# Zero-filling the per-chunk expert row buffers in DRAM before the token scatter, with the ordering around it

A Trainium2 kernel in raw Bass, reviewed for correctness before it was run.

## The reference

~~~python
import numpy as np
import jax
import jax.numpy as jnp
def _softmax(x, axis=-1):
    return jax.nn.softmax(x, axis=axis)
def _gelu(x):
    return jax.nn.gelu(x, approximate=True)
def _silu(x):
    return jax.nn.silu(x)
def _sigmoid(x):
    return jax.nn.sigmoid(x)
def _layernorm(x, axis=-1, eps=1e-05):
    m = jnp.mean(x, axis=axis, keepdims=True)
    v = jnp.var(x, axis=axis, keepdims=True)
    return (x - m) / jnp.sqrt(v + eps)
def _scatter_add(tgt, idx, src, axis=0):
    return tgt.at[idx].add(src)
def _segment_sum(src, seg, n):
    return jax.ops.segment_sum(src, seg, n)
kernel_name = 'mk_seq_postln_d1_jaxref_r8_513749'
def setup_inputs(seed: int=0):
    np.random.seed(seed)
    _w = jnp.asarray
    def _L0_attn_setup():
        import jax, jax.numpy as jnp
        import numpy as np
        import math
        FEATURE_DIM = 128
        NUM_HEADS = 16
        HEAD_SIZE = FEATURE_DIM // NUM_HEADS
        key = jax.random.key(seed)
        ks = jax.random.split(key, 5)
        B, T, C = (4, 256, FEATURE_DIM)
        scale = 1.0 / math.sqrt(C)
        x = jax.random.normal(ks[0], (B, T, C), dtype=jnp.float32)
        W_qkv = jax.random.uniform(ks[1], (3 * C, C), jnp.float32, -scale, scale)
        b_qkv = jax.random.uniform(ks[2], (3 * C,), jnp.float32, -scale, scale)
        W_out = jax.random.uniform(ks[3], (C, C), jnp.float32, -scale, scale)
        b_out = jax.random.uniform(ks[4], (C,), jnp.float32, -scale, scale)
        return {'x': x, 'W_qkv': W_qkv, 'b_qkv': b_qkv, 'W_out': W_out, 'b_out': b_out}
    _L0_attn_in = _L0_attn_setup()
    def _L0_ffn_setup():
        import jax, jax.numpy as jnp
        import numpy as np
        NUM_EXPERTS = 8
        TOP_K = 2
        ROUTE_SCALE = 1.0
        DIM = 128
        HID = 128
        B, S = (2, 512)
        key = jax.random.key(seed)
        ks = jax.random.split(key, 9)
        sc = 0.05
        return {'x': jax.random.normal(ks[0], (B, S, DIM), dtype=jnp.float32), 'gate_w': jax.random.normal(ks[1], (NUM_EXPERTS, DIM), dtype=jnp.float32) * sc, 'w1': jax.random.normal(ks[2], (NUM_EXPERTS, HID, DIM), dtype=jnp.float32) * sc, 'w2': jax.random.normal(ks[3], (NUM_EXPERTS, DIM, HID), dtype=jnp.float32) * sc, 'w3': jax.random.normal(ks[4], (NUM_EXPERTS, HID, DIM), dtype=jnp.float32) * sc, 'sw1': jax.random.normal(ks[5], (HID, DIM), dtype=jnp.float32) * sc, 'sw2': jax.random.normal(ks[6], (DIM, HID), dtype=jnp.float32) * sc, 'sw3': jax.random.normal(ks[7], (HID, DIM), dtype=jnp.float32) * sc, 'expert_bias': jnp.zeros((NUM_EXPERTS,), dtype=jnp.float32)}
    _L0_ffn_in = _L0_ffn_setup()
    _d = {'L0_attn_x': _L0_attn_in['x'], 'L0_attn_W_qkv': _L0_attn_in['W_qkv'], 'L0_attn_b_qkv': _L0_attn_in['b_qkv'], 'L0_attn_W_out': _L0_attn_in['W_out'], 'L0_attn_b_out': _L0_attn_in['b_out'], 'L0_ffn_gate_w': _L0_ffn_in['gate_w'], 'L0_ffn_w1': _L0_ffn_in['w1'], 'L0_ffn_w2': _L0_ffn_in['w2'], 'L0_ffn_w3': _L0_ffn_in['w3'], 'L0_ffn_sw1': _L0_ffn_in['sw1'], 'L0_ffn_sw2': _L0_ffn_in['sw2'], 'L0_ffn_sw3': _L0_ffn_in['sw3'], 'L0_ffn_expert_bias': _L0_ffn_in['expert_bias']}
    _x0 = _d['L0_attn_x']
    _d['L0_attn_x'] = jax.random.normal(jax.random.fold_in(jax.random.key(seed), 1), (32, 256, 128), dtype=_x0.dtype)
    del _x0
    return _d
def reference(L0_attn_x, L0_attn_W_qkv, L0_attn_b_qkv, L0_attn_W_out, L0_attn_b_out, L0_ffn_gate_w, L0_ffn_w1, L0_ffn_w2, L0_ffn_w3, L0_ffn_sw1, L0_ffn_sw2, L0_ffn_sw3, L0_ffn_expert_bias):
    def _L0_attn_ref(x, W_qkv, b_qkv, W_out, b_out):
        import jax, jax.numpy as jnp
        import numpy as np
        import math
        FEATURE_DIM = 128
        NUM_HEADS = 16
        HEAD_SIZE = FEATURE_DIM // NUM_HEADS
        B, T, C = x.shape
        H, hs = (NUM_HEADS, HEAD_SIZE)
        qkv = x @ W_qkv.T + b_qkv
        qkv = qkv.reshape(B, T, H, 3 * hs)
        q = qkv[..., :hs]
        k = qkv[..., hs:2 * hs]
        v = qkv[..., 2 * hs:]
        att = jnp.einsum('bthd,bshd->bhts', q, k) / math.sqrt(hs)
        att_prob = jax.nn.softmax(att, axis=-1)
        att_v = jnp.einsum('bhts,bshd->bthd', att_prob, v)
        att_v = att_v.reshape(B, T, C)
        return att_v @ W_out.T + b_out
    def _L0_ffn_ref(x, gate_w, w1, w2, w3, sw1, sw2, sw3, expert_bias):
        import jax, jax.numpy as jnp
        import numpy as np
        NUM_EXPERTS = 8
        TOP_K = 2
        ROUTE_SCALE = 1.0
        DIM = 128
        HID = 128
        B, S = (2, 512)
        bs, slen, dim = x.shape
        xf = x.reshape(-1, dim)
        scores = jax.nn.sigmoid((xf @ gate_w.T).astype(jnp.float32))
        _, sel = jax.lax.top_k(scores + expert_bias[None, :], TOP_K)
        top_scores = jnp.take_along_axis(scores, sel, axis=1) * ROUTE_SCALE
        flat_sel = sel.reshape(-1)
        order = jnp.argsort(flat_sel, stable=True)
        scores_sorted = top_scores.reshape(-1)[order]
        tok_idx = order // TOP_K
        expert_ids = flat_sel[order]
        routed = xf[tok_idx]
        routed = (routed.astype(jnp.float32) * scores_sorted[:, None]).astype(x.dtype)
        out_r = jnp.zeros_like(routed)
        for e in range(NUM_EXPERTS):
            m = (expert_ids == e)[:, None]
            h = jax.nn.silu(routed @ w1[e].T) * (routed @ w3[e].T)
            out_r = out_r + jnp.where(m, h @ w2[e].T, jnp.zeros((), routed.dtype))
        shared = jax.nn.silu(xf @ sw1.T) * (xf @ sw3.T) @ sw2.T
        out_r = (out_r.astype(jnp.float32) * scores_sorted[:, None]).astype(x.dtype)
        out = shared.at[tok_idx].add(out_r)
        return out.reshape(bs, slen, dim)
    x = L0_attn_x
    x = _layernorm(x + _L0_attn_ref(x, L0_attn_W_qkv, L0_attn_b_qkv, L0_attn_W_out, L0_attn_b_out), axis=-1)
    x = _layernorm(x + _L0_ffn_ref(x, L0_ffn_gate_w, L0_ffn_w1, L0_ffn_w2, L0_ffn_w3, L0_ffn_sw1, L0_ffn_sw2, L0_ffn_sw3, L0_ffn_expert_bias), axis=-1)
    return x
_drawn_inputs = setup_inputs
def setup_inputs(seed=0):
    import zlib
    import numpy as np
    out = dict(_drawn_inputs(seed))
    spreads = {'L0_ffn_expert_bias': (0.0, 0.31)}
    factors = {'L0_ffn_gate_w': 2.791}
    for name, (base, spread) in spreads.items():
        noise = np.random.default_rng([zlib.crc32(name.encode()), seed]).standard_normal(out[name].shape)
        drawn = base * np.exp(spread * noise) if base else spread * noise
        out[name] = jnp.asarray(drawn.astype(out[name].dtype))
    for name, factor in factors.items():
        out[name] = (out[name] * factor).astype(out[name].dtype)
    return out
~~~

## The kernel before

This version produced NaN or inf:

~~~text
NonfiniteError: rows_dram0 has 1452 nan elements, 2.1484375%
~~~

Parts that the change does not touch are left out, as marked.

~~~python
from contextlib import ExitStack
import numpy as np
import concourse.bass as bass
from concourse import mybir
ALU = mybir.AluOpType
ACT = mybir.ActivationFunctionType
AX_X = mybir.AxisListType.X
F32 = mybir.dt.float32
BF16 = mybir.dt.bfloat16
F32R = mybir.dt.float32r
P = 128
RING = 4
PARTS = 3
QPART = (0, 0, 0, 1, 1, 2)
KPART = (0, 1, 2, 0, 1, 0)
TWO_ONES = float(np.array([0x3F803F80], np.uint32).view(np.float32)[0])
HALF = 64
class Batch:
    def __init__(self, i, c, batches):
        self.i, self.c = i, c
        self.n = i * RING + c
        self.ring = c % RING
# ... lines 23 to 32 left out
def attention_moe_layer(nc, x, xT, wqT, wkT, wvT, bq, bk, bv, woT, bo, gateT, ebias, rank, w1T, w3T, w2T, out):
    C, N = xT.shape
    B = 32
    T = N // B
    NT = T // P
    D = 8
    H = C // D
    E = gateT.shape[1]
    TILES = N // P
    SCALE = float(D) ** -0.5
    EPS = 1e-5
    G = 512
    GT = G // P
    GROUPS = N // G
    ROW = C + 4
    WIDE = 3 * C
    NC = len(QPART)
    ROWS = NC * D
    PAIRS = H // 2
    assert C == P and H == 16 and NT == 2 and ROWS + 2 <= HALF
    with ExitStack() as ctx:
        def sb(name, shape, dt=F32):
            return ctx.enter_context(nc.sbuf_tensor(name, shape, dt))
        def sem(name):
            return ctx.enter_context(nc.semaphore(name))
        q_parts_dram = nc.dram_tensor("q_parts_dram", [RING, H, D, NC, T], BF16, kind="Internal").ap()
        k_parts_dram = nc.dram_tensor("k_parts_dram", [RING, H, D, NC, T], BF16, kind="Internal").ap()
        class Chunk:
            def __init__(self, c, first, batches, quads_before):
                self.c, self.first, self.last = c, first, first + batches - 1
                self.t0, self.n = first * NT, batches * NT
                self.k0, self.quads = quads_before, -(-(2 * self.n + E - 1) // 4)
                self.groups = range(self.t0 // GT, (self.t0 + self.n) // GT)
                self.rows_dram = nc.dram_tensor(f"rows_dram{c}", [self.quads * 4 * P, ROW], F32, kind="Internal").ap()
                self.y_dram = nc.dram_tensor(f"y_dram{c}", [self.quads * 4 * P, C], F32, kind="Internal").ap()
        chunks = []
        for batches in (6, 8, 8, 6, 4):
            before = chunks[-1] if chunks else None
            chunks.append(Chunk(len(chunks), before.last + 1 if before else 0, batches, before.k0 + before.quads if before else 0))
        assert chunks[-1].last == B - 1 and all(c.first % 2 == 0 for c in chunks)
        QUADS = chunks[-1].k0 + chunks[-1].quads
        MOST = max(c.n for c in chunks)
        def chunk_of_quad(k):
            return next(c for c in chunks if c.k0 <= k < c.k0 + c.quads)
        def chunk_of_group(g):
            return next(c for c in chunks if g in c.groups)
        wq_sb, wk_sb, wv_sb, wo_sb = (sb(n, [P, C]) for n in ("wq_sb", "wk_sb", "wv_sb", "wo_sb"))
        bq_sb, bk_sb, bqs = sb("bq_sb", [P, 1]), sb("bk_sb", [P, 1]), sb("bqs", [P, 1])
# ... lines 81 to 112 left out
        banks = [ctx.enter_context(nc.psum_tensor(f"bank{n}", [P, 512], F32)) for n in range(8)]
        max_ps, score_ps, av_ps, misc = banks[0:3], banks[3:6], banks[6], banks[7]
        left, right = misc[:, 0:T], misc[:, T:2 * T]
        W = 2 * D + 2
# ... lines 117 to 144 left out
        MAX_BANK, MAX_BACK = three_banks(3)
        EXP_BANK, EXP_BACK = three_banks(9)
# ... lines 147 to 151 left out
        PE_YK, PE_VQ, PE_TOK, PE_BACK = 0, 2, 4, 6
        DVE_RES, DVE_STATS, DVE_AGGR, DVE_TOK = 1, 2, 4, 9
        ACT_K, ACT_ATT, ACT_V, ACT_Q, ACT_NORM, ACT_ATTC, ACT_X1T = 2, 4, 5, 6, 9, 13, 14
        CONSTANTS = 11
        ROUTE_SLOT, ACT_ROUTE, ROUTE_STEPS = 4, 1, 26
        route_ps = misc[:, 344:360]
        assert (2 * NT - 1) * 4 * W + P <= 344 and 360 <= 3 * P - NT * E
        def routed_in(s):
            return next((c for c in chunks if c.last + ROUTE_SLOT == s and s < B + 3), None)
        def steps(c, n):
            return c.c * ROUTE_STEPS + n
        exps, biased, equal = (sb(n, [P, MOST, E]) for n in ("exps", "biased", "equal"))
        best = sb("best", [P, MOST])
        chosen, pos_score = sb("chosen", [P, 2 * MOST * E]), sb("pos_score", [P, 2 * MOST * E])
        picked = sb("picked", [P, 4 * MOST * E])
        used = sb("used", [P, E * MOST])
        counts = sb("counts", [P, E * MOST], BF16)
        carry = {n: sb(f"carry{n}", [P, E, n]) for n in sorted({c.n for c in chunks})}
        less, before_row, all_rows = sb("less", [P, E]), sb("before_row", [P, P], BF16), sb("all_rows", [P, P], BF16)
        padded, ends, offset = sb("padded", [P, E]), sb("ends", [P, E + 1]), sb("offset", [P, E])
        slot_score = sb("slot_score", [P, 4 * TILES])
        slots_of = sb("slots_of", [P, 2 * TILES], mybir.dt.uint32)
        SUBS = 4 * max(c.quads for c in chunks)
        sub_int, sub_start = sb("sub_int", [1, SUBS], mybir.dt.int32), sb("sub_start", [1, SUBS])
        passed, passed_sum = sb("passed", [1, SUBS, E - 1]), sb("passed_sum", [1, SUBS])
        expert_of = sb("expert_of", [1, 4 * QUADS], mybir.dt.int32)
        exp_logits, route_step, counts_mm = sem("exp_logits"), sem("route_step"), sem("counts_mm")
        tables_set, carry_set = sem("tables_set"), sem("carry_set")
        score_put = sem("score_put")
        rows_out = [[sem(f"rows_out{c.c}_{choice}") for choice in range(2)] for c in chunks]
        def scores_of(c, choice):
            first = 4 * c.t0 + (2 + choice) * c.n
            return slot_score[:, first:first + c.n]
        def slot_column(c, choice, i):
            first = 2 * c.t0 + choice * c.n + i
            return slots_of[:, first:first + 1]
        def scatter_plan():
            queue, plan = [], {}
            for s in range(-4, B + 3):
                for c in chunks[:-1]:
                    if s == c.last + ROUTE_SLOT + 1:
                        queue += [(c, choice, i) for choice in range(2) for i in range(c.n)]
                for place in range(2):
                    many = 2 if s < B - 4 else 4
                    plan[s, place], queue = queue[:many], queue[many:]
            return plan, queue + [(chunks[-1], choice, i) for choice in range(2) for i in range(chunks[-1].n)]
        SCATTERS, LAST_SCATTERS = scatter_plan()
        def slots(engine, body):
            for s in range(-4, B + 3):
                body(Slot(0, s))
        XQ, GY = 3, 8
        LOAD_AT = (B, B, B)
        xq = [sb(f"xq{r}", [P, 4, ROW]) for r in range(XQ)]
        xT_q, silu, hid, hidT, y_q = ([probs[2 * n + r][:].rearrange("p j t -> p (j t)") for r in range(2)] for n in range(5))
        act_s, hid_s = (probs[n][:].rearrange("p j t -> p (j t)") for n in (10, 11))
        y_out = [probs[n][:].rearrange("p j t -> p (j t)").rearrange("p (a c) -> p a c", c=C) for n in (12, 13, 14)]
        YO = len(y_out)
        gathered = [stack[:].rearrange("p h t -> p (h t)").bitcast(F32).rearrange("p (a c) -> p a c", c=C) for stack in q_stack + k_stack]
        s_hi, s_lo = sb("s_hi", [P, G], F32R), sb("s_lo", [P, G], F32R)
        wall_up, wall_down = wall[:].rearrange("p e c -> p (e c)"), wall[:].rearrange("p e c -> p (e c)")[:, 2 * C:]
        stats2, mv2 = sb("stats2", [P, TILES, 6]), sb("mv2", [P, TILES, 2])
        var_eps2, rstd2, shift2 = (sb(n, [P, TILES]) for n in ("var_eps2", "rstd2", "shift2"))
        xT_ps, up_ps, hidT_ps, y_ps, sT_ps, s1_ps, s3_ps = banks[0], banks[1:3], banks[3], banks[4], banks[5], banks[6], banks[7]
        xq_in = [sem(f"xq_in{r}") for r in range(XQ)]
        xT_T, xT_set, up_mm, silu_set, hid_set, hid_T, hidT_set, down_mm, yq_set = (
            sem(n) for n in ("xT_T", "xT_set", "up_mm", "silu_set", "hid_set", "hid_T", "hidT_set", "down_mm", "yq_set"))
        y_kept = [sem(f"y_kept{r}") for r in range(2)]
        w_hi_set, w_lo_set = sem("w_hi_set"), sem("w_lo_set")
        s_T, s_hi_set, s_lo_set, s_up, act_s_set, hid_s_set, s_down, base_set = (
            sem(n) for n in ("s_T", "s_hi_set", "s_lo_set", "s_up", "act_s_set", "hid_s_set", "s_down", "base_set"))
        gather_in = [sem(f"gather_in{r}") for r in range(GY)]
        combined, stats2_set, mv2_set, eps2_set, rstd2_set, shift2_set, norm_set = (
            sem(n) for n in ("combined", "stats2_set", "mv2_set", "eps2_set", "rstd2_set", "shift2_set", "norm_set"))
        out_sent = [sem(f"out_sent{r}") for r in range(YO)]
        SHARED_AT = [12 + (11 * g) // 5 for g in range(GROUPS)]
        COMBINE_AT = (15, 17, 19, 22, 24, 26, 28, 32, 34, 36, 38, 40, 42, 49, 51, 53)
        LAST_STEP = COMBINE_AT[-1] + 3
        NORM_AT = []
        for g in range(GROUPS):
            c = chunk_of_group(g)
            after = COMBINE_AT[chunks[c.c + 1].groups[0]] if c.c + 1 < len(chunks) else COMBINE_AT[c.groups[-1]] + 2
            NORM_AT.append(after + 1 + c.groups.index(g) if c.c + 1 < len(chunks) else after)
        def shared_in(k, piece):
            return [g for g in range(GROUPS) if SHARED_AT[g] + piece == k]
        def combined_in(k, part):
            return [g for g in range(GROUPS) if COMBINE_AT[g] + part == k]
        def normed_in(k):
            return [g for g in range(GROUPS) if NORM_AT[g] == k]
        def kept(c, r):
            return 16 * len([k for k in range(c.k0 + c.quads) if k % 2 == r])
        block = ctx.enter_context(nc.Block())
        @block.sync
        def _(sp):
            sp.dma_start(wq_sb[:], wqT).then_inc(w_in, 16)
            def load(b):
                sp.dma_start(xT_sb[b.ring][:], xT[:, bass.ds(b.n * T, T)]).then_inc(xT_in[b.ring], 16)
            load(Batch(0, 0, B))
            for dst, src in ((wk_sb, wkT), (bq_sb, bq), (bk_sb, bk)):
                sp.dma_start(dst[:], src).then_inc(w_in, 16)
            sp.dma_start(wv_sb[:], wvT).then_inc(wv_in, 16)
            def load_rows(k):
                c = chunk_of_quad(k)
                for choice in range(2):
                    sp.wait_ge(rows_out[c.c][choice], 16 * c.n)
                if k >= XQ:
                    sp.wait_ge(xT_T, k - XQ + 1)
                    sp.wait_ge(hid_set, 4 * (k - XQ + 1))
                q = k - c.k0
                sp.dma_start(xq[k % XQ][:], c.rows_dram[4 * P * q:4 * P * (q + 1), :].rearrange("(a p) c -> p a c", p=P)
                             ).then_inc(xq_in[k % XQ], 16)
            def keep_products(k):
                c = chunk_of_quad(k)
                q = k - c.k0
                sp.wait_ge(yq_set, k + 1)
                sp.dma_start(c.y_dram[4 * P * q:4 * P * (q + 1), :].rearrange("(a p) c -> p a c", p=P),
                             y_q[k % 2].rearrange("p (a c) -> p a c", c=C)).then_inc(y_kept[k % 2], 16)
            def slot(t):
                b = t.stack
                if b.live and b.later(RING):
                    sp.wait_ge(score_mm, b.count(H, H * (1 - RING)))
                elif b.live:
                    sp.wait_ge(k_ones, 2 * (b.c + 1))
                b = t.load
                if b.live:
                    if b.later(RING) and not t.stack.later(RING):
                        sp.wait_ge(v_mm, b.count(1, 1 - RING))
                    load(b)
                b = t.stack
                if b.live:
                    sp.wait_ge(parts_out, b.count(96, 96))
                    for stack, dram in ((q_stack, q_parts_dram), (k_stack, k_parts_dram)):
                        for u in range(2):
                            sp.dma_start(stack[b.ring][HALF * u:HALF * u + ROWS, :, :],
                                         dram[b.ring].rearrange("(g u) d c t -> u (d c) g t", u=2)[u]).then_inc(stack_in[b.ring], 16)
                b = t.neg
                if b.live:
                    sp.wait_ge(max_rows_set, b.count(1, 1))
                    for u in range(2):
                        sp.dma_start(q_stack[b.ring][HALF * u + ROWS:HALF * u + ROWS + 2, :, :],
                                     max_rows[H * u:H * u + H, :]).then_inc(max_in[b.ring], 16)
                b = t.soft
                if b.live:
                    if b.later(2):
                        sp.wait_ge(xbo_set, b.count(1, -1))
                    sp.dma_start(x_sb[b.ring % 2][:], x[bass.ds(b.n * NT, NT), :, :].rearrange("i p c -> p i c")).then_inc(x_in[b.ring], 16)
                for k in range(XQ):
                    if LOAD_AT[k] == t.s:
                        load_rows(k)
                b = t.proj
                if b.live:
                    sp.wait_ge(split_step, b.count(8, 4))
                    for part in range(PARTS):
                        first, count = QPART.index(part), QPART.count(part)
                        assert KPART[first:first + count] == tuple(range(count))
                        sp.dma_start(k_parts_dram[b.ring, :, :, first:first + count].rearrange("h d c t -> (h d) c t"),
                                     k_parts[b.ring % 2][:, 0:count, :]).then_inc(parts_out, 16)
                    sp.wait_ge(split_step, b.count(8, 8))
                    for part in range(PARTS):
                        first, count = QPART.index(part), QPART.count(part)
                        sp.dma_start(q_parts_dram[b.ring, :, :, first:first + count].rearrange("h d c t -> (h d) c t"),
                                     q_parts[b.ring % 2][:, part:part + 1, :].to_broadcast([P, count, T])).then_inc(parts_out, 16)
            slots(sp, slot)
            def step(k):
                if XQ <= k + XQ - 1 < QUADS:
                    load_rows(k + XQ - 1)
                if 0 < k <= QUADS:
                    keep_products(k - 1)
            for k in range(LAST_STEP):
                step(k)
            for r in range(YO):
                sp.wait_ge(out_sent[r], 16 * len(range(r, GROUPS, YO)))
        @block.gpsimd
        def _(pool):
            pool.memset(ident[:], 0.0).then_inc(consts_set, 1)
            pool.wait_ge(consts_set, 1)
            pool.affine_select(out=ident[:], in_=ident[:], compare_op=ALU.not_equal, fill=1.0, base=0,
                               pattern=[[-1, P]], channel_multiplier=1).then_inc(consts_set, 1)
            pool.memset(minus_half[:], -0.5).then_inc(consts_set, 1)
            pool.memset(minus_one[:], -1.0).then_inc(consts_set, 1)
            pool.memset(ones[:], 1.0).then_inc(consts_set, 1)
            pool.wait_ge(consts_set, 5)
            pool.tensor_copy(ident_bf[:], ident[:]).then_inc(consts_set, 1)
            columns = ident[:].rearrange("p (g w) -> p g w", w=32)
            pool.tensor_copy(used_first[:, 0:4 * W].rearrange("p (g w) -> p g w", w=W), columns[:, :, 0:W]).then_inc(consts_set, 1)
            pool.tensor_copy(used_first[:, 4 * W:P].rearrange("p (g w) -> p g w", g=4), columns[:, :, W:32]).then_inc(consts_set, 1)
            def tables():
                pool.memset(picked[:, 0:P], 0.0).then_inc(tables_set, 1)
                pool.memset(all_rows[:], 1.0).then_inc(tables_set, 1)
                pool.memset(less[:], -2.0 ** 30).then_inc(tables_set, 1)
                pool.memset(ends[:, 0:1], 0.0).then_inc(tables_set, 1)
                pool.memset(x1_rows[:, :, C:ROW], 0.0).then_inc(tables_set, 1)
                pool.iota(sub_int[:], [[P, SUBS]], base=0, channel_multiplier=0).then_inc(tables_set, 1)
                pool.wait_ge(tables_set, 6)
                pool.affine_select(out=picked[:, P:2 * P], in_=picked[:, 0:P], compare_op=ALU.is_ge, fill=1.0, base=0,
                                   pattern=[[-1, P]], channel_multiplier=1).then_inc(tables_set, 1)
                pool.tensor_copy(sub_start[:], sub_int[:]).then_inc(tables_set, 1)
                pool.wait_ge(tables_set, 8)
                pool.tensor_copy(before_row[:], picked[:, P:2 * P]).then_inc(tables_set, 1)
                for n, flags in carry.items():
                    pool.memset(flags[:], 1.0).then_inc(carry_set, 1)
                pool.wait_ge(carry_set, len(carry))
                for n, flags in carry.items():
                    pool.memset(flags[:, :, 0:1], 0.0).then_inc(carry_set, 1)
            def scatter(c, choice, i):
                if i == 0 and choice == 0:
                    pool.wait_ge(route_step, steps(c, 23))
                if i == 0 and choice == 1:
                    pool.wait_ge(rows_out[c.c][0], 16 * c.n)
                if i == 0:
                    pool.tensor_copy(x1_rows[:, c.t0:c.t0 + c.n, C], scores_of(c, choice)).then_inc(score_put, 1)
                    pool.wait_ge(score_put, 2 * c.c + choice + 1)
                pool.indirect_dma_start(c.rows_dram, bass.IndirectOffsetOnAxis(ap=slot_column(c, choice, i), axis=0),
                                        x1_rows[:, c.t0 + i, :], None).then_inc(rows_out[c.c][choice], 16)
            def scatters(s, place):
                if s == 1 and place == 0:
                    tables()
                for c, choice, i in SCATTERS[s, place]:
                    scatter(c, choice, i)
            def slot(t):
                b = t.neg
                if b.live:
                    negated = negmax[b.ring % 2][:].rearrange("p i (u g) -> p i u g", u=2)
                    two = max_two[b.ring % 2]
                    pool.wait_ge(max_red, b.count(H, H))
                    if b.later(2):
                        pool.wait_ge(max_T, b.count(1, -1))
                    pool.tensor_tensor(two[:, :, :, 0, :], negated, ones[:], ALU.mult).then_inc(max_hi_set, 1)
                    pool.wait_ge(max_hi_set, b.count(1, 1))
                    pool.tensor_tensor(two[:, :, :, 1, :], negated, two[:, :, :, 0, :], ALU.subtract).then_inc(max_lo_set, 1)
                scatters(t.s, 0)
                p, o = t.proj, t.tail
                k_split, q_split = k_parts[p.ring % 2], q_parts[p.ring % 2]
                if o.live:
# ... lines 385 to 447 left out
                tiles = slice(c.t0, c.t0 + c.n)
                pool.tensor_tensor(rstd2[:, tiles], var_eps2[:, tiles], minus_half[:, 0:c.n], ALU.pow).then_inc(rstd2_set, 1)
            for g in range(GROUPS):
                gather(g)
                c = chunk_of_group(g)
                if c.c and g == c.groups[0]:
                    root(chunks[c.c - 1])
            root(chunks[-1])
        @block.scalar
        def _(act_e):
            def load_constants():
                for dst, src in ((wo_sb, woT), (bo_sb, bo.to_broadcast([P, C])),
                                 (gate_sb, gateT), (ebias_sb, ebias.to_broadcast([P, E])), (rank_sb, rank.to_broadcast([P, E])),
                                 (w_stage[0], w1T[:, 0, :]), (w_stage[1], w3T[:, 0, :]), (w_stage[2], w2T[:, 0, :]),
                                 (wall[:, :, 0:C], w1T[:, 1:E + 1, :]), (wall[:, :, C:2 * C], w3T[:, 1:E + 1, :]),
                                 (wall[:, :, 2 * C:WIDE], w2T[:, 1:E + 1, :])):
                    act_e.dma_start(dst[:], src).then_inc(c_in, 16)
                for head in range(H):
                    half, u, hh = head // 8, head // 4 % 2, head % 4
                    row = half * 64 + hh * 2 * D + u * D
                    act_e.dma_start(bv_sb[row:row + D, :], bv[0, 0:1, head * D:head * D + D].rearrange("o d -> d o")).then_inc(bv_in, 16)
            def exp_of_logits(c):
                act_e.wait_ge(logits_set, c.last + 1)
                if c.c:
                    act_e.wait_ge(route_step, steps(c, 2 - ROUTE_STEPS))
                nc.scalar.activation(exps[:, 0:c.n, :], logits[:, c.t0:c.t0 + c.n, :], ACT.Exp, scale=-1.0).then_inc(exp_logits, 1)
            def slot(t):
                routing = routed_in(t.s)
                for h in range(H):
                    b = t.soft
                    if b.live:
                        act_e.wait_ge(score_mm, b.count(H, h + 1))
                        if h % 4 == 0 and b.later(1):
                            act_e.wait_ge(av_mm, b.count(4, h // 4 - 3))
                        nc.scalar.activation(probs[h][:], score_ps[EXP_BANK[h]][:].rearrange("p (j t) -> p j t", j=NT), ACT.Exp).then_inc(exp_done, 1)
                    if routing and h == ACT_ROUTE:
                        exp_of_logits(routing)
                    b = t.tail
                    if b.live and h == ACT_ATT:
                        act_e.wait_ge(av_mm, b.count(4, 4))
                        if b.later(1):
                            act_e.wait_ge(tok_T, b.count(1, 0))
                        nc.scalar.activation(attT[:], av_ps[:].rearrange("p (a t) -> p a t", a=2), ACT.Copy).then_inc(att_sb, 1)
                    if b.live and h == ACT_ATTC:
                        act_e.wait_ge(back_T, b.count(1, 1))
                        if b.c == 0 and not b.looped:
                            act_e.wait_ge(bv_in, 16 * H)
                        if b.later(1):
                            act_e.wait_ge(y_mm, b.count(1, 0))
                        nc.scalar.activation(attc[:], right, ACT.Identity, bias=bv_sb[:, 0:1]).then_inc(attc_set, 1)
                    b = t.norm
                    if b.live and h == ACT_NORM:
                        act_e.wait_ge(shift_step, b.count(2, 2))
                        if b.later(1):
                            act_e.wait_ge(x1_T, b.count(1, 0))
# ... lines 503 to 550 left out
            slots(act_e, slot)
            exp_of_logits(chunks[-1])
            def rows_to_sbuf(k):
                act_e.wait_ge(xT_T, k + 1)
# ... lines 555 to 557 left out
            def silu_of(k):
# ... lines 559 to 561 left out
                for a in range(4):
                    act_e.wait_ge(up_mm, 4 * k + a + 1)
                    nc.scalar.activation(silu[k % 2][:, a * P:(a + 1) * P], up_ps[a // 2][:, a % 2 * 2 * C:a % 2 * 2 * C + C], ACT.Silu,
                                         scale=xq[k % XQ][:, a, C:C + 1]).then_inc(silu_set, 1)
            def products_to_sbuf(k):
                act_e.wait_ge(down_mm, k + 1)
# ... lines 568 to 588 left out
            def step(k):
                if k + 1 < QUADS:
                    rows_to_sbuf(k + 1)
                if k < QUADS:
                    silu_of(k)
                for g in normed_in(k):
                    norm(g)
                if 0 < k <= QUADS:
                    products_to_sbuf(k - 1)
                for g in shared_in(k, 1):
# ... lines 599 to 606 left out
        def _(pe):
            def shifted_scores(b, h, j):
# ... lines 609 to 612 left out
                if j == 0 and (b.later(1) or h >= EXP_BACK[h]):
                    pe.wait_ge(exp_done, b.count(H, h + 1 - EXP_BACK[h]))
                first, last = HALF * (h % 2), HALF * (h % 2) + ROWS + 2
                mm = pe.matmul(score_ps[EXP_BANK[h]][:, j * T:(j + 1) * T], k_stack[b.ring][first:last, h // 2, j * P:(j + 1) * P],
                               q_stack[b.ring][first:last, h // 2, :], start=True, stop=True)
                if j == NT - 1:
                    mm.then_inc(score_mm, 1)
            def row_maxima_scores(b, h, i):
                if i == 0 and h == 0:
                    pe.wait_ge(stack_in[b.ring], b.lap(64, 64))
                if i == 0 and (b.later(1) or h >= MAX_BACK[h]):
                    pe.wait_ge(max_red, b.count(H, h + 1 - MAX_BACK[h]))
                other = 1 - h % 2
                first, last = HALF * other, HALF * other + ROWS
                mm = pe.matmul(max_ps[MAX_BANK[h]][:, i * T:(i + 1) * T], q_stack[b.ring][first:last, h // 2, i * P:(i + 1) * P],
                               k_stack[b.ring][first:last, h // 2, :], start=True, stop=True)
                if i == NT - 1:
                    mm.then_inc(max_mm, 1)
# ... lines 631 to 650 left out
            def slot(t):
                routing = routed_in(t.s)
                for p in range(PAIRS):
# ... lines 654 to 705 left out
                    if b.live and p == PE_TOK:
                        pe.wait_ge(att_sb, b.count(1, 1))
                        for i in range(NT):
                            for half in range(2):
                                first = (2 * i + half) * 4 * W
                                mm = pe.transpose(misc[:, first:first + P], attT[:, half, i * P:(i + 1) * P], used_first[:])
                        mm.then_inc(tok_T, 1)
                    b = t.gated
# ... lines 714 to 757 left out
            def rows_turned(k):
# ... lines 759 to 763 left out
                for a in range(4):
                    mm = pe.transpose(xT_ps[:, a * P:(a + 1) * P], xq[k % XQ][:, a, 0:C], ident[:])
                mm.then_inc(xT_T, 1)
            registers = [[pe.alloc_register(f"expert{r}_{a}") for a in range(4)] for r in range(2)]
            def experts(k):
                c = chunk_of_quad(k)
                pe.wait_ge(route_step, steps(c, ROUTE_STEPS))
                pe.load(registers[k % 2], expert_of[0:1, 4 * k:4 * k + 4])
# ... lines 772 to 798 left out
            def shared_turned(g):
                if g:
                    pe.wait_ge(s_lo_set, g)
                else:
                    pe.wait_ge(route_step, steps(chunks[-1], 19))
                for i in range(GT):
                    mm = pe.transpose(sT_ps[:, i * P:(i + 1) * P], x1_rows[:, g * GT + i, 0:C], ident[:])
# ... lines 806 to 824 left out
            def step(k):
                if k + 1 < QUADS:
                    rows_turned(k + 1)
                if 0 < k <= QUADS:
                    hidden_turned(k - 1)
                if k < QUADS:
                    experts(k)
                    up(k)
                if 0 < k <= QUADS:
                    down(k - 1)
                if k == 0:
                    pe.wait_ge(exp_done, H * B)
                    counts_over_rows(chunks[-1], sT_ps)
                for g in shared_in(k, 2):
                    shared_down(g)
# ... lines 840 to 847 left out
        def _(dve):
# ... lines 849 to 858 left out
            def route_steps(c, h):
# ... lines 860 to 863 left out
                exp_neg, key, same, top = exps[:, 0:n, :], biased[:, 0:n, :], equal[:, 0:n, :], best[:, 0:n]
                first = chosen[:, 0:size].rearrange(by_tile, e=E)
                second = chosen[:, size:2 * size].rearrange(by_tile, e=E)
                place = pos_score[:, 0:size].rearrange(by_tile, e=E)
# ... lines 868 to 872 left out
                ps = route_ps if c.last + ROUTE_SLOT < B + 3 else sT_ps
                subs = 4 * c.quads
                slot_and_score = slot_score[:, 4 * c.t0:4 * (c.t0 + n)]
                if h == 2:
# ... lines 877 to 885 left out
                if h == 3:
                    dve.wait_ge(route_step, steps(c, 2))
                    nc.vector.tensor_tensor(key, score, bias, ALU.add).then_inc(route_step, 1)
                    dve.wait_ge(route_step, steps(c, 3))
                    nc.vector.tensor_reduce(top, key, AX_X, ALU.max).then_inc(route_step, 1)
                if h == 4:
                    dve.wait_ge(route_step, steps(c, 4))
# ... lines 893 to 895 left out
                if h == 5:
                    dve.wait_ge(route_step, steps(c, 6))
                    nc.vector.tensor_reduce(top, same, AX_X, ALU.max).then_inc(route_step, 1)
                    dve.wait_ge(route_step, steps(c, 7))
                    nc.vector.tensor_tensor(first, same, top_all, ALU.is_equal).then_inc(route_step, 1)
                if h == 6:
                    dve.wait_ge(route_step, steps(c, 8))
                    nc.vector.scalar_tensor_tensor(key, first, -3.0e38, key, ALU.mult, ALU.add).then_inc(route_step, 1)
                    dve.wait_ge(route_step, steps(c, 9))
                    nc.vector.tensor_reduce(top, key, AX_X, ALU.max).then_inc(route_step, 1)
                    dve.wait_ge(route_step, steps(c, 10))
                    nc.vector.tensor_tensor(same, key, top_all, ALU.is_equal).then_inc(route_step, 1)
                if h == 7:
                    dve.wait_ge(route_step, steps(c, 11))
                    nc.vector.tensor_tensor(same, same, order, ALU.mult).then_inc(route_step, 1)
                    dve.wait_ge(route_step, steps(c, 12))
                    nc.vector.tensor_reduce(top, same, AX_X, ALU.max).then_inc(route_step, 1)
                    dve.wait_ge(route_step, steps(c, 13))
                    nc.vector.tensor_tensor(second, same, top_all, ALU.is_equal).then_inc(route_step, 1)
                if h == 8:
                    dve.wait_ge(route_step, steps(c, 14))
                    nc.vector.tensor_tensor(used_here.rearrange("p (e n) -> p n e", e=E), first, second, ALU.add).then_inc(route_step, 1)
                    dve.wait_ge(route_step, steps(c, 15))
                    nc.vector.tensor_tensor_scan(counts_here, carry[n][:].rearrange("p e n -> p (e n)"), used_here, 0.0,
# ... lines 920 to 950 left out
                if h == 15:
                    dve.wait_ge(route_step, steps(c, 25))
                    nc.vector.tensor_scalar(expert_of[:, 4 * c.k0:4 * c.k0 + subs], passed_sum[:, 0:subs], float(WIDE), None,
                                            ALU.mult).then_inc(route_step, 1)
            def slot(t):
                routing = routed_in(t.s)
                for h in range(H):
# ... lines 958 to 964 left out
                    if b.live:
# ... lines 966 to 969 left out
                        nc.vector.tensor_reduce(negmax[b.ring % 2][:, :, column], max_ps[MAX_BANK[h]][:].rearrange("p (i s) -> p i s", i=NT),
                                                AX_X, ALU.max, negate=True).then_inc(max_red, 1)
                    b = t.norm
                    if b.live and h == DVE_RES:
# ... lines 974 to 1024 left out
            def hidden(k):
                if k >= 2:
                    dve.wait_ge(hid_T, k - 1)
                for a in range(4):
                    dve.wait_ge(silu_set, 4 * k + a + 1)
                    nc.vector.scalar_tensor_tensor(hid[k % 2][:, a * P:(a + 1) * P], up_ps[a // 2][:, a % 2 * 2 * C + C:a % 2 * 2 * C + 2 * C],
                                                   xq[k % XQ][:, a, C:C + 1], silu[k % 2][:, a * P:(a + 1) * P],
                                                   ALU.mult, ALU.mult).then_inc(hid_set, 1)
            def shared_low(g):
# ... lines 1034 to 1074 left out
            def step(k):
                if 0 < k <= QUADS:
                    hidden_to_sbuf(k - 1)
                if k < QUADS:
                    hidden(k)
                if k == 0:
                    for h in range(9, H):
                        route_steps(chunks[-1], h)
                for g in combined_in(k, 1):
                    statistics(g)
                for g in combined_in(k, 0):
                    combine(g)
                    c = chunk_of_group(g)
                    if c.c and g == c.groups[0]:
                        shift(chunks[c.c - 1])
                if k == COMBINE_AT[-1] + 2:
                    shift(chunks[-1])
                for g in shared_in(k, 2):
                    base(g)
# ... lines 1094 to 1097 left out
            for h in range(9):
                route_steps(chunks[-1], h)
            for k in range(LAST_STEP):
                step(k)
_OUT_SHAPE = (32, 256, 128)
def kernel(**inputs):
# ... lines 1104 to 1107 left out
    C = x.shape[-1]
    D, P_ = 8, 128
    H = C // D
    E = a["L0_ffn_gate_w"].shape[0]
# ... lines 1112 to 1138 left out
    args = [nc.dram_tensor(n, v.shape, mybir.dt.from_np(v.dtype), kind="ExternalInput").ap() for n, v in arrays.items()]
    out = nc.dram_tensor("out", (x.size // C // P_, P_, C), F32, kind="ExternalOutput").ap()
# ... lines 1141 to 1144 left out
~~~

## The change

Each chunk's `rows_dram` pads every expert's segment to whole 128-row tiles, and the scatter writes only the rows that hold a token, so the padding was read back as NaN. The change zeroes `xq[0]` once on GpSimd. The ScalarE queue then copies it over every 512-row quad of every chunk, two quads per slot from slot -2, long before that chunk's scatters begin. The scatters wait for their chunk's blanking, and the first load into `xq[0]` waits for all of it. Padding rows then carry zero features and a zero score, and pass through the experts as zeros.

~~~diff
--- before.py
+++ after.py
@@ -176,9 +176,10 @@
         passed, passed_sum = sb("passed", [1, SUBS, E - 1]), sb("passed_sum", [1, SUBS])
         expert_of = sb("expert_of", [1, 4 * QUADS], mybir.dt.int32)
         exp_logits, route_step, counts_mm = sem("exp_logits"), sem("route_step"), sem("counts_mm")
         tables_set, carry_set = sem("tables_set"), sem("carry_set")
-        score_put = sem("score_put")
+        score_put, blank_set = sem("score_put"), sem("blank_set")
+        blanked = [sem(f"blanked{c.c}") for c in chunks]
         rows_out = [[sem(f"rows_out{c.c}_{choice}") for choice in range(2)] for c in chunks]
         def scores_of(c, choice):
             first = 4 * c.t0 + (2 + choice) * c.n
             return slot_score[:, first:first + c.n]
@@ -198,8 +199,9 @@
         SCATTERS, LAST_SCATTERS = scatter_plan()
         def slots(engine, body):
             for s in range(-4, B + 3):
                 body(Slot(0, s))
+        BLANK_FROM, BLANKS = -2, 2
         XQ, GY = 3, 8
         LOAD_AT = (B, B, B)
         xq = [sb(f"xq{r}", [P, 4, ROW]) for r in range(XQ)]
         xT_q, silu, hid, hidT, y_q = ([probs[2 * n + r][:].rearrange("p j t -> p (j t)") for r in range(2)] for n in range(5))
@@ -252,8 +254,11 @@
             def load_rows(k):
                 c = chunk_of_quad(k)
                 for choice in range(2):
                     sp.wait_ge(rows_out[c.c][choice], 16 * c.n)
+                if k == 0:
+                    for other in chunks:
+                        sp.wait_ge(blanked[other.c], 16 * other.quads)
                 if k >= XQ:
                     sp.wait_ge(xT_T, k - XQ + 1)
                     sp.wait_ge(hid_set, 4 * (k - XQ + 1))
                 q = k - c.k0
@@ -328,8 +333,9 @@
                                pattern=[[-1, P]], channel_multiplier=1).then_inc(consts_set, 1)
             pool.memset(minus_half[:], -0.5).then_inc(consts_set, 1)
             pool.memset(minus_one[:], -1.0).then_inc(consts_set, 1)
             pool.memset(ones[:], 1.0).then_inc(consts_set, 1)
+            pool.memset(xq[0][:], 0.0).then_inc(blank_set, 1)
             pool.wait_ge(consts_set, 5)
             pool.tensor_copy(ident_bf[:], ident[:]).then_inc(consts_set, 1)
             columns = ident[:].rearrange("p (g w) -> p g w", w=32)
             pool.tensor_copy(used_first[:, 0:4 * W].rearrange("p (g w) -> p g w", w=W), columns[:, :, 0:W]).then_inc(consts_set, 1)
@@ -354,8 +360,9 @@
                     pool.memset(flags[:, :, 0:1], 0.0).then_inc(carry_set, 1)
             def scatter(c, choice, i):
                 if i == 0 and choice == 0:
                     pool.wait_ge(route_step, steps(c, 23))
+                    pool.wait_ge(blanked[c.c], 16 * c.quads)
                 if i == 0 and choice == 1:
                     pool.wait_ge(rows_out[c.c][0], 16 * c.n)
                 if i == 0:
                     pool.tensor_copy(x1_rows[:, c.t0:c.t0 + c.n, C], scores_of(c, choice)).then_inc(score_put, 1)
@@ -470,10 +477,18 @@
                 act_e.wait_ge(logits_set, c.last + 1)
                 if c.c:
                     act_e.wait_ge(route_step, steps(c, 2 - ROUTE_STEPS))
                 nc.scalar.activation(exps[:, 0:c.n, :], logits[:, c.t0:c.t0 + c.n, :], ACT.Exp, scale=-1.0).then_inc(exp_logits, 1)
+            def blanks(first):
+                for k in range(max(first, 0), min(first + BLANKS, QUADS)):
+                    c = chunk_of_quad(k)
+                    if k == 0:
+                        act_e.wait_ge(blank_set, 1)
+                    act_e.dma_start(c.rows_dram[4 * P * (k - c.k0):4 * P * (k - c.k0 + 1), :].rearrange("(p a) c -> p a c", a=4),
+                                    xq[0][:]).then_inc(blanked[c.c], 16)
             def slot(t):
                 routing = routed_in(t.s)
+                blanks((t.s - BLANK_FROM) * BLANKS)
                 for h in range(H):
                     b = t.soft
                     if b.live:
                         act_e.wait_ge(score_mm, b.count(H, h + 1))
~~~

## The check

The check is the build for the chip, then a run in the instruction-level simulator with its race detector on. The run must end, and the outputs must be finite and agree with the reference within bounds. The ways it can end:

A. it passes
B. a data race: two accesses to the same memory (SBUF, PSUM or DRAM) that nothing orders, a PSUM bank conflict among them
C. a semaphore race: a wait that different increments can meet, or an increment or clear that is not ordered with a wait and can change what the wait sees
D. deadlock or hang: instructions wait on each other for ever, whether the build finds the cycle, the simulator stops, or the run times out
E. NaN or inf turns up in an output or on the way
F. wrong values: finite, but they differ from the reference by more than the check allows
G. a read of memory that was never written or still holds another tile's data, or an access out of bounds
H. the build refuses the kernel: no space, an operand or instruction that the hardware rules do not allow, or a check of the builder such as low-precision accumulation
I. the chip stops the program with an error

## The review, before the run

**Coverage of the blanking.** With E = 8 and batches (6, 8, 8, 6, 4), the chunks have n = 12, 16, 16, 12, 8 tiles. `quads` is 8, 10, 10, 8, 6, so QUADS is 42.
- `blanks((t.s - BLANK_FROM) * BLANKS)` gives empty ranges at s = -4 and -3, `range(0, 2)` at s = -2, and `range(40, 42)` at s = 18. It is empty from s = 19 on.
- Every quad is blanked exactly once, and `k - c.k0` stays within the chunk.

**Shapes.** The target is 512 rows of 132 viewed as `"(p a) c -> p a c", a=4`, which is [128, 4, 132], the shape of `xq[0]`. Both sides are F32, so no cast is asked of a hardware-generated DMA. The view covers all 512 rows. Its row order differs from the load's `(a p)`, but the source is all zeros.

**`xq[0]`: memset, then DMA reads, then load.**
- The memset carries `blank_set`, and ScalarE waits for 1 before k = 0. Later blanks follow in program order.
- The first overwriter is `load_rows(0)` on Sync at s = 32. It waits `blanked[other.c], 16 * other.quads` for every chunk, so no blanking DMA is still reading.
- `load_rows(1)` and `load_rows(2)` use other buffers, and `load_rows(3)` comes later on Sync.

**`rows_dram`: blank, then scatter, then load.**
- GpSimd waits `blanked[c.c], 16 * c.quads` before the first choice-0 scatter. The remaining scatters of the chunk follow on the same engine.
- Loads wait for both `rows_out` totals, and Sync has already seen every blanking total at k = 0.

**Semaphore counts.** Each `blanked[c]` gets 16 per quad, and both waiters ask for the full total of 128, 160, 160, 128 or 96. Several DMAs share a semaphore in flight, but no wait is on a partial sum, so no later increment can stand in for an earlier one. `blank_set` has one increment and one wait.

**Deadlock.**
- The memset stands in GpSimd's preamble, behind only GpSimd's own constants.
- Chunk 0 is blanked in slots -2 to 1 and its scatters start at slot 10. The other queued chunks are blanked by slots 6, 11 and 15, and scatter from 18, 26 and 32. The last chunk is blanked by slot 18 and scatters after the slots.
- ScalarE issues each chunk's blanks slots before that chunk's scatters begin, so no cycle arises.

**Uninitialised reads.** The old report of 1452 NaNs is 11 rows of 132, and 2.148% matches one 512-row quad, so padding explains it. The worst padded extent for chunk 0 is 24 + 7 = 31 tiles of 32. A zero row gives `ACT.Silu` of zero with scale zero, and `hid` is zero. `keep_products` writes all of `y_dram`.

**Resources.** No SBUF is added. Six semaphores are added, and the visible ones stay below the 256 on the core, of which some are reserved.

**Downstream, which the old run did not complete.**
- `load_rows(k + 2)` waits on `hid_set` for quad k - 1, which does not need a later `keep_products`.
- The base pieces at `SHARED_AT[g] + 2` come before `COMBINE_AT[g]` for the groups worked out: 14 before 15, 20 before 22, 36 before 38, 42 before 49.
- The final `shift` and `norm` fall at step 55, inside `LAST_STEP` = 56.
- `xq` reuse waits for both the transposes and `hid_set`, which covers the `Silu` scale reads.

**Least trust.** The expert phase after slot 32, including gather and combine, is partly left out of view and the failing run never finished it. A fault there would show up as wrong values or a race. The hand-set `COMBINE_AT` table suggests that phase has been run to the end in some form. The changed lines themselves leave no open suspicion.

Chances: A 0.79, B 0.05, C 0.02, D 0.02, E 0.03, F 0.05, G 0.02, H 0.02, I 0.00.

Forecast: A

## The result

The version failed with a data race.

~~~text
PsumBankConflict: PSUM bank conflict (core 0): Activation READ(bank1) and the earlier PE WRITE(bank1) both use PSUM bank 1, partitions 0-31, and nothing orders them: the earlier instruction is PE instruction #3666 and engine Activation is only synchronized with PE instructions through #3665. Two engines may not access one 2048-byte PSUM bank within the same 32-partition quadrant at the same time, reads included and whether or not their bytes overlap (here partitions 0-127 on PE and 0-127 on Activation): the bank is one single-ported RAM per partition and the hardware does not arbitrate. On trn2 the NEFF runs to completion and NRT reports TRAINIUM_NC_ERROR_TYPE_PSUM_COLLISION (NRT_EXEC_COMPLETED_WITH_ERR, code 1004), a colliding read can return corrupted data and a colliding Activation or DVE write is mostly dropped; measured for every pairing of a PE write, an Activation read or write and a DVE read or write in one block, clean across quadrants and across banks. Order the two with a semaphore wait, or put them on different banks. (neuron-cc's scheduler fences such pairs, in a pass concourse does not run; Tile serializes the accesses to each PSUM bank.)
Prior Instruction I-11233 :  PE Matmult out=[dt.float32@bank1_set+256:[[512, 128], [1, 256]]] in=[dt.float32@wall_set:R[PE_tmp_11231][[3072, 128], [1, 256]], dt.float32@probs0_set+128:[[512, 128], [1, 128]]] start_tensor_calc=True stop_tensor_calc=True tile_size=(128, 128) tile_position=(0, 0)  update:S[up_mm]++1
Current Instruction I-4883 : ACT Activation wait:S[up_mm]>=1 out=[dt.float32@probs2_set:[[512, 128], [1, 128]]] in=[dt.float32@bank1_set:[[512, 128], [1, 128]], 0, dt.float32@xq0_set+128:[[528, 128], [1, 1]], 0] func=ActivationFunctionType.Silu  update:S[silu_set]++1
~~~

## The repair

A later version passed the same check. Against the failing version:

~~~diff
--- before.py
+++ after.py
@@ -569,19 +569,19 @@
                 act_e.wait_ge(xT_T, k + 1)
                 if k >= 2:
                     act_e.wait_ge(up_mm, 4 * (k - 1))
                 nc.scalar.activation(xT_q[k % 2], xT_ps[:], ACT.Copy).then_inc(xT_set, 1)
             def silu_of(k):
                 if k >= 2:
                     act_e.wait_ge(hid_set, 4 * (k - 1))
                 act_e.wait_ge(xq_in[k % XQ], 16 * (k // XQ + 1))
                 for a in range(4):
-                    act_e.wait_ge(up_mm, 4 * k + a + 1)
+                    act_e.wait_ge(up_mm, 4 * k + 2 * (a // 2) + 2)
                     nc.scalar.activation(silu[k % 2][:, a * P:(a + 1) * P], up_ps[a // 2][:, a % 2 * 2 * C:a % 2 * 2 * C + C], ACT.Silu,
                                          scale=xq[k % XQ][:, a, C:C + 1]).then_inc(silu_set, 1)
             def products_to_sbuf(k):
                 act_e.wait_ge(down_mm, k + 1)
                 if k >= 2:
                     act_e.wait_ge(y_kept[k % 2], 16 * (k // 2))
                 nc.scalar.activation(y_q[k % 2], y_ps[:], ACT.Copy).then_inc(yq_set, 1)
             def shared_high(g):
                 act_e.wait_ge(s_T, g + 1)
@@ -1035,19 +1035,19 @@
             def hidden_to_sbuf(k):
                 dve.wait_ge(hid_T, k + 1)
                 if k >= 2:
                     dve.wait_ge(down_mm, k - 1)
                 nc.vector.tensor_copy(hidT[k % 2], hidT_ps[:]).then_inc(hidT_set, 1)
             def hidden(k):
                 if k >= 2:
                     dve.wait_ge(hid_T, k - 1)
                 for a in range(4):
-                    dve.wait_ge(silu_set, 4 * k + a + 1)
+                    dve.wait_ge(silu_set, 4 * k + 2 * (a // 2) + 2)
                     nc.vector.scalar_tensor_tensor(hid[k % 2][:, a * P:(a + 1) * P], up_ps[a // 2][:, a % 2 * 2 * C + C:a % 2 * 2 * C + 2 * C],
                                                    xq[k % XQ][:, a, C:C + 1], silu[k % 2][:, a * P:(a + 1) * P],
                                                    ALU.mult, ALU.mult).then_inc(hid_set, 1)
             def shared_low(g):
                 dve.wait_ge(s_hi_set, g + 1)
                 nc.vector.tensor_tensor(s_lo[:], sT_ps[:], s_hi[:], ALU.subtract).then_inc(s_lo_set, 1)
             def shared_hidden(g):
                 dve.wait_ge(act_s_set, g + 1)
                 dve.wait_ge(s_up, 2 * g + 2)
~~~

## Which parts matter

Each of these was run through the same check:

- only the part of the repair at lines 578 to 578 (from `act_e.wait_ge(up_mm, 4 * k + a + 1)`) of the failing version: failed with a data race ("PsumBankConflict: PSUM bank conflict (core 0): DVE READ(bank1) and the earlier Activation READ(bank1) both use PSUM bank 1, partitions 0-31, and nothing orders them: the earlier instruction is Activation instruction #881 and engine DVE is only synchronized with Activation instructions through #880. Two engines may not access one 2048-byte PSUM bank within the same 32-partition quadrant at the same time, reads included and whether or not their bytes overlap (here partitions 0-127 on Activation and 0-127 on DVE): the bank is one single-ported RAM per parti")
- only the part of the repair at lines 1044 to 1044 (from `dve.wait_ge(silu_set, 4 * k + a + 1)`) of the failing version: failed with a data race, as before

## Why

The fault is not in the lines the change added. It lies in the expert phase, in unchanged lines. The previous version stopped earlier on `rows_dram0 has 1452 nan elements`, so its report did not show this conflict.

**The layout.** `up_ps` is `banks[1:3]`, two banks of 512 fp32 columns. Quad k has four pieces, a = 0 to 3. Piece a sits in `up_ps[a // 2]` at column `a % 2 * 2 * C` and takes 256 columns. Pieces 0 and 1 share bank 1, and pieces 2 and 3 share bank 2. The first 128 columns of a piece are read by ScalarE and the next 128 by VectorE.

**The waits.** They count single pieces:
- ScalarE in `silu_of`: `act_e.wait_ge(up_mm, 4 * k + a + 1)`.
- VectorE in `hidden`: `dve.wait_ge(silu_set, 4 * k + a + 1)`.

Each wait orders a reader behind the bytes it needs. For a = 0 and a = 2, neither orders it behind the second piece in the same bank.

**The reported event.** The Activation waits `up_mm]>=1`, which is 4·0 + 0 + 1, so k = 0 and a = 0. It reads `bank1` from column 0 and takes its scale from `xq0_set+128`, column C of piece 0.

The PE matmul writes `bank1_set+256` for 256 columns and reads `probs0_set+128`, which is piece 1 of `xT_q[0]`. ScalarE is synchronized only through #3665, and the write is #3666. So `up_mm` at 1 lets the Silu of piece 0 read bank 1 while the matmul of piece 1 may still be writing it. The columns do not overlap, but the bank and partitions do.

**The second pair.** With only line 578 repaired, the check reports a DVE read against an Activation read of bank 1. `hidden` at a = 0 waits for one `silu_set` increment of its quad. The Silu of a = 1 is the next Activation to read that bank, and nothing orders the two. By the code, the DVE read of piece 0 also had no order against the matmul of piece 1. No run reports that pair.

**The repair.** `4 * k + 2 * (a // 2) + 2` gives 4k + 2 for a = 0 and 1, and 4k + 4 for a = 2 and 3. ScalarE now enters a bank only after both matmuls into it. VectorE enters only after both Silu reads of it, and so after both matmuls too.

This is a real ordering of the bank, not a silenced check. Both lines are needed: line 578 alone leaves the DVE and Activation pair, and line 1044 alone fails "as before". The other lines in the repair's diff are context.

**The blanking.** It has no part in this failure. This run got past loading quad 0 to its first Silu, and the repair leaves the blanking as it was in a version that passes.

**Not settled.** No run reports the same pattern on bank 2 by name; it follows from the index `a // 2`. The body of `up` is left out, so what orders the next quad's writes after these reads is known only from the pass of the repaired version.

## On a chip

It could do harm on a chip. The Trainium skill's page "PSUM — Partial Sum Buffer" reports that a TensorE write against a ScalarE read, and a ScalarE read against a VectorE read, in one bank and quadrant raise `PSUM_COLLISION` when they overlap in time, disjoint columns included; the run ends with status 1004 and colliding reads mostly return wrong data. Whether these instructions would overlap in a given run was not measured here.

## The review in hindsight

The review put its least trust in the right phase, noting that the failing run "never finished it", but gave a race only 0.05 and never went through that phase's PSUM banks.

Its step "`xq` reuse waits for both the transposes and `hid_set`, which covers the `Silu` scale reads" checked the scale operand of the very instruction that failed and left out its PSUM operand. It also assumed that the `COMBINE_AT` table "suggests that phase has been run to the end in some form". A hand-set table shows no such thing.

The body of `up` is left out, but enough was printed:
- `up_ps` is `banks[1:3]`.
- The index `up_ps[a // 2]` puts two pieces in one bank.
- The waits in `silu_of` and `hidden` both end in `+ a + 1`, one piece at a time.

Setting a = 0 beside a = 1 gives a Silu and a DVE read of one bank with no wait between them in the printed lines. The wait on `up_mm` suggests the same for the matmul.

The analysis of the blanking itself stands. The repair did not touch it.

## What to carry to other kernels

Order PSUM accesses by bank and quadrant, not by bytes: when several pieces share a bank and quadrant, check that something orders each engine's access against every other engine's access there, the other pieces included; two readers on different engines count as a conflict too. Where a wait has the form "one per piece" and the tile index has the form `a // 2`, work out a = 0 against a = 1 for every pair of engines. When a change cures a fault that stopped the run early, review the printed code after that point as if it were new, since the earlier failure says nothing about it.
